# A change to a kernel

A Trainium2 kernel in Tile for eight cores. Each change is traced through the code before it is run; then its result is given, and at the end why.

## The inputs

From the reference program:

~~~python
kernel_name = 'mk_flamingo_gated_d2_seqx_r8_3d45a7'
~~~

The reference program's inputs, by name, type and shape, before any split over the cores:

~~~text
x: bfloat16 [8, 128, 512]
ctx_4096: bfloat16 [8, 128, 512]
mask_1x1xSxS2_ff0: bfloat16 [1, 1, 128, 128]
g_xattn: bfloat16 [2]
g_ffn: bfloat16 [2]
L0_ffn_W_base: bfloat16 [512, 512]
L0_ffn_b_base: bfloat16 [512]
L0_ffn_W_gate: bfloat16 [8, 512]
L0_ffn_A: bfloat16 [8, 16, 512]
L0_ffn_B: bfloat16 [8, 512, 16]
L1_xattn_Wq: bfloat16 [4096, 512]
L1_xattn_Wk: bfloat16 [1024, 512]
L1_xattn_Wv: bfloat16 [1024, 512]
L1_xattn_Wo: bfloat16 [512, 4096]
L1_xattn_q_norm_w: bfloat16 [128]
L1_xattn_k_norm_w: bfloat16 [128]
L1_ffn_lora_A: bfloat16 [8, 16, 512]
L1_ffn_lora_B: bfloat16 [8, 512, 16]
L1_ffn_W: bfloat16 [512, 512]
L1_ffn_bias: bfloat16 [512]
L1_ffn_lora_weights: bfloat16 [8]
~~~

## The kernel

This version passes the check below. Lines that stand in the diff are not repeated here, as marked.

~~~python
import numpy as np
import ml_dtypes
from concourse import mybir
BF = mybir.dt.bfloat16
F32 = mybir.dt.float32
ALU = mybir.AluOpType
ACT = mybir.ActivationFunctionType
AX = mybir.AxisListType
EPS = 1e-5
C8 = ("core_a", "core_b", "hbm")
RG = [list(range(8))]
def input_shard_spec():
    return {
        "x": (C8, None, None),
        "ctx_4096": (C8, None, None),
        "L0_ffn_W_base": (C8, None),
        "L0_ffn_W_gate": (C8, None),
        "L0_ffn_A": (C8, None, None),
        "L0_ffn_B": (None, C8, None),
        "L1_xattn_Wq": (C8, None),
        "L1_xattn_Wk": (C8, None),
        "L1_xattn_Wv": (C8, None),
        "L1_xattn_Wo": (None, C8),
        "L1_ffn_lora_B": (None, C8, None),
        "L1_ffn_W": (C8, None),
    }
def dft_tables():
    L, M = 128, 256
    t, s = np.arange(L), np.arange(M)
    T = {k: np.zeros((L, L)) for k in ("F1", "Fs", "C1", "C2", "VE1", "VE2", "VO1", "VO2", "WO", "IE1", "IE2", "IO1", "IO2")}
    ext = np.zeros((M, L))
    ext[s, np.minimum(s, L - 1)] = 1
    re = lambda f: np.cos(2 * np.pi * f * t / L)
    im = lambda f: -np.sin(2 * np.pi * f * t / L)
    rem = lambda f: np.cos(2 * np.pi * f * s / M) @ ext
    imm = lambda f: -np.sin(2 * np.pi * f * s / M) @ ext
    for k in range(64):
        fe, fo = 2 * k, 2 * k + 1
        z = 0.0 if k == 0 else 1.0
        w = 1.0 if k == 0 else 2.0
        T["F1"][:, k] = re(k)
        T["F1"][:, 64 + k] = re(64) if k == 0 else im(k)
        T["Fs"][:, k] = z * im(k)
        T["Fs"][:, 64 + k] = z * re(k)
        c, sn = np.cos(2 * np.pi * k * t / L), np.sin(2 * np.pi * k * t / L)
        T["C1"][k] = w / L * c
        T["C1"][64 + k] = np.cos(np.pi * t) / L if k == 0 else w / L * c
        T["C2"][k] = z * w / L * sn
        T["C2"][64 + k] = -z * w / L * sn
        T["VE1"][:, k] = rem(fe)
        T["VE1"][:, 64 + k] = rem(128) if k == 0 else imm(fe)
        T["VE2"][:, k] = z * imm(fe)
        T["VE2"][:, 64 + k] = z * rem(fe)
        T["VO1"][:, k] = rem(fo)
        T["VO1"][:, 64 + k] = imm(fo)
        T["VO2"][:, k] = imm(fo)
        T["VO2"][:, 64 + k] = rem(fo)
        T["WO"][:, k] = np.cos(2 * np.pi * fo * t / M)
        T["WO"][:, 64 + k] = -np.sin(2 * np.pi * fo * t / M)
        c, sn = np.cos(2 * np.pi * fe * t / M), np.sin(2 * np.pi * fe * t / M)
        T["IE1"][k] = w / M * c
        T["IE1"][64 + k] = np.cos(np.pi * t) / M if k == 0 else w / M * c
        T["IE2"][k] = -z * w / M * sn
        T["IE2"][64 + k] = z * w / M * sn
        c, sn = np.cos(2 * np.pi * fo * t / M), np.sin(2 * np.pi * fo * t / M)
        T["IO1"][k] = T["IO1"][64 + k] = 2 / M * c
# ... lines 67 to 72 stand in the diff
    T = dft_tables()
    table = np.concatenate([T[k] for k in ORDER], axis=1).astype(ml_dtypes.bfloat16)
    cdram = nc.inline_tensor(np.ascontiguousarray(table), name="cst_tables")
    out = outs[0]
    import contextlib
    es = contextlib.ExitStack()
    with es:
        sb = es.enter_context(tc.sbuf_pool(name="sb", bufs=1))
        wk = es.enter_context(tc.sbuf_pool(name="wk", bufs=2))
        ps = es.enter_context(tc.psum_pool(name="ps", bufs=1))
        def mm_tile(shape, dtype=F32, tag="bg", bufs=2):
            return ps.tile(shape, dtype, tag=tag, bufs=bufs, name=tag)
        ctxT_all = sb.tile([128, 8, 512], BF, name="ctxT_all")
        f0_all = sb.tile([128, 8, 388], BF, name="f0_all")
        f1_all = sb.tile([128, 8, 256], BF, name="f1_all")
        wq_all = [sb.tile([128, 8, 512], BF, name=f"wq_all{i}") for i in range(4)]
        wo_all = [sb.tile([128, 8, 512], BF, name=f"wo_all{i}") for i in range(4)]
        kT_all = sb.tile([128, 8, 128], BF, name="kT_all")
        v_all = sb.tile([128, 8, 128], BF, name="v_all")
        out_all = sb.tile([128, 8, 512], BF, name="out_all")
        shared = [ctxT_all, f0_all, f1_all, *wq_all, *wo_all, kT_all, v_all, out_all]
        cc = es.enter_context(tc.collective(replica_groups=RG, shared_outs=[s[:] for s in shared], sems=len(shared)))
        sems = {id(s): m for s, m in zip(shared, cc.sems)}
        def gather(dst, src):
            inc = cc.remote_dma_broadcast_einops(dst[:], src, remote_sem=sems[id(dst)], repeat="R p f -> S p R f")
            cc.wait_inc(sems[id(dst)], inc, acquire=[dst[:]])
        def a2a(dst, src):
            inc = cc.remote_dma_broadcast_einops(dst[:], src, remote_sem=sems[id(dst)], rearrange="R p S f -> S p R f")
            cc.wait_inc(sems[id(dst)], inc, acquire=[dst[:]])
        es.enter_context(tc.manual_schedule(engines={mybir.EngineType.PE, mybir.EngineType.DVE, mybir.EngineType.Activation, mybir.EngineType.Pool}))
        nc.scalar.preload_act_table_set("natural_log_exp_and_others")
        late = []
        I = {k: v[:] for k, v in ins.items()}
        def bcast(name):
            v = I[name].unsqueeze(0)
            return v.broadcast_to([128, v.shape[1]])
        def load(shape, name, src, eng, is_late=False):
            t = sb.tile(shape, BF, name=name)
            d = eng.dma_start(out=t[:], in_=src)
            if is_late:
                late.append((is_late, d))
            return t
        x = load([128, 512], "x", I["x"][0], nc.sync)
        ctx = load([128, 512], "ctx", I["ctx_4096"][0], nc.scalar)
        cst = sb.tile([128, len(ORDER), 128], BF, name="cst")
        cflat = cst[:].rearrange("p a b -> p (a b)")
        nc.sync.dma_start(out=cflat[:, 0:512], in_=cdram[:, 0:512])
        K = {k: cst[:, i, :] for i, k in enumerate(ORDER)}
        idt = sb.tile([128, 128], BF, name="idt")
        nc.gpsimd.memset(idt[:], 1.0)
        nc.gpsimd.affine_select(idt[:], idt[:], [[-1, 128]], ALU.is_equal, 0.0, base=0, channel_multiplier=1)
        ident = idt[:]
        epst = sb.tile([128, 1], F32, name="epst")
        nc.vector.memset(epst[:], EPS)
        onest = sb.tile([128, 128], BF, name="onest")
        nc.vector.memset(onest[:], 1.0)
        K["ones"] = onest[:]
        g4 = sb.tile([128, 4], BF, name="g4")
        nc.gpsimd.dma_start(out=g4[:, 0:2], in_=bcast("g_xattn"))
        nc.gpsimd.dma_start(out=g4[:, 2:4], in_=bcast("g_ffn"))
        f0r = sb.tile([81, 512], BF, name="f0r")
        nc.sync.dma_start(out=f0r[0:64, :], in_=I["L0_ffn_W_base"])
        nc.sync.dma_start(out=f0r[64:80, :], in_=I["L0_ffn_A"][0])
        nc.scalar.dma_start(out=f0r[80:81, :], in_=I["L0_ffn_W_gate"])
        b0 = load([64, 8, 16], "b0", I["L0_ffn_B"].rearrange("e o r -> o e r"), nc.scalar)
        nc.sync.dma_start(out=cflat[:, 512:], in_=cdram[:, 512:])
        wkr = load([128, 512], "wkr", I["L1_xattn_Wk"], nc.sync)
        wvr = load([128, 512], "wvr", I["L1_xattn_Wv"], nc.sync)
        qkn = sb.tile([128, 2], BF, name="qkn")
        nc.gpsimd.dma_start(out=qkn[:, 0:1], in_=I["L1_xattn_q_norm_w"].unsqueeze(1))
        nc.gpsimd.dma_start(out=qkn[:, 1:2], in_=I["L1_xattn_k_norm_w"].unsqueeze(1))
        wq = load([128, 4, 512], "wq", I["L1_xattn_Wq"].rearrange("(h p) d -> p h d", p=128), nc.sync, True)
        wo = load([128, 4, 512], "wo", I["L1_xattn_Wo"].rearrange("(c p) f -> p c f", p=128), nc.sync, 2)
        bias0 = load([128, 512], "bias0", bcast("L0_ffn_b_base"), nc.sync, 2)
        mask = load([128, 128], "mask", I["mask_1x1xSxS2_ff0"][0, 0], nc.sync, 2)
        a1 = load([128, 512], "a1", I["L1_ffn_lora_A"].rearrange("n r d -> (n r) d"), nc.sync, 2)
        w1r = load([64, 512], "w1r", I["L1_ffn_W"], nc.sync, 2)
        b1 = load([64, 8, 16], "b1", I["L1_ffn_lora_B"].rearrange("e o r -> o e r"), nc.sync, 2)
        cf = load([128, 1], "cf", I["L1_ffn_lora_weights"].unsqueeze(1).broadcast_to([8, 16]), nc.sync, 2)
        bias1 = load([128, 512], "bias1", bcast("L1_ffn_bias"), nc.sync, 2)
        def rsqrt_of(o, i, scale=1.0, bias=None):
            nc.scalar.activation(o, i, ACT.Ln, scale=scale, bias=epst[:, 0:1] if bias is None else bias)
            nc.scalar.activation(o, o, ACT.Exp, scale=-0.5)
        def stats(src):
            st = wk.tile([128, 6], F32, name="st")
            nc.vector.bn_stats(st[:], src)
            mv = wk.tile([128, 2], F32, name="mv")
            nc.vector.bn_aggr(mv[:], st[:])
            return mv
        def transposes(srcs, np_=128):
            tp = mm_tile([128, 4, 128], BF, tag="tr", bufs=1)
            for j, s_ in enumerate(srcs):
                nc.tensor.transpose(tp[:, j, 0:np_], s_, ident[0:np_, 0:np_])
            return tp
        def chunks(t, n=4):
            return [t[:, j * 128:(j + 1) * 128] for j in range(n)]
        B = {}
        def ctx_dft(n, f, tag, bufs):
            p_ = mm_tile([128, 512], tag=tag, bufs=bufs)
            nc.tensor.matmul(p_[:], K[f], ctx[:], start=True, stop=True)
            B[n] = sb.tile([128, 512], BF, name="s" + n)
            nc.scalar.copy(B[n][:], p_[:])
        def hold(level, after):
# ... lines 176 to 181 stand in the diff
        tp = transposes(chunks(ctx))
        mb = sb.tile([128, 1], BF, name="mb")
        nc.vector.tensor_copy(mb[:], mv[:, 0:1])
# ... lines 185 to 205 stand in the diff
            nc.scalar.activation(scr[:], src, ACT.Copy, accum_out=sm[:])
            nc.scalar.mul(sm[:], sm[:], -1.0 / 512)
            nc.scalar.activation(dst, src, ACT.Identity, bias=sm[:, 0:1])
# ... lines 209 to 226 stand in the diff
        nm = sb.tile([128, 4], F32, name="nm")
        for j in range(4):
# ... lines 229 to 276 stand in the diff
        nc.vector.reciprocal(tg[:], tg[:])
        nc.vector.tensor_scalar(tg[:], tg[:], -2.0, 1.0, ALU.mult, ALU.add)
        qk = sb.tile([128, 1], F32, name="qk")
        nc.vector.tensor_scalar(qk[:], qkn[:, 0:1], qkn[:, 1:2], 128.0 ** -0.5, ALU.mult, ALU.mult)
        at = mm_tile([128, 512], tag="acc", bufs=1)
        wpe = mm_tile([128, 512], tag="cr", bufs=3)
        nc.tensor.matmul(wpe[:], K["F1"], WT[:], start=True, stop=True)
        wpp = mm_tile([128, 512], tag="cr", bufs=3)
# ... lines 285 to 297 stand in the diff
        def ksq(hb):
            ksqs[hb] = wk.tile([128, 512], BF, name="ksq")
            nc.scalar.activation(ksqs[hb][:], kps[hb][:].rearrange("p a b -> p (a b)"), ACT.Square)
        def kssq(hb):
            sp = mm_tile([128, 512], tag="sm", bufs=1)
            nc.tensor.matmul(sp[:], K["ones"], ksqs[hb][:], start=True, stop=True)
            rks[hb] = wk.tile([128, 512], F32, name="rk")
            rsqrt_of(rks[hb][:], sp[:], scale=1.0 / 128)
        def kfin(hb):
            nc.vector.scalar_tensor_tensor(kT_m[:, 4 * hb:4 * hb + 4, :].rearrange("p a b -> p (a b)"), kps[hb][:].rearrange("p a b -> p (a b)"), qk[:, 0:1], rks[hb][:], ALU.mult, ALU.mult)
        vps = {}
        def pe_v0(hb, bs):
            if bs[0] == 0:
                vps[hb] = mm_tile([128, 4, 128])
            for b in bs:
                for j in range(4):
                    nc.tensor.matmul(vps[hb][:, b, :], ctxT_all[:, 4 * hb + b, j * 128:(j + 1) * 128], wvT[:, j, :], start=j == 0, stop=j == 3)
# ... lines 315 to 362 stand in the diff
        nc.vector.reciprocal(gs[:], gs[:])
        hw = sb.tile([128, 8, 16], BF, name="hw")
# ... lines 365 to 374 stand in the diff
        sx2 = sb.tile([128, 1], F32, name="sx2")
        nc.vector.scalar_tensor_tensor(x2[:], bp[:], sc0[:, 0:1], xpb[:], ALU.mult, ALU.add, accum_out=sx2[:])
        nc.vector.tensor_scalar(sx2[:], sx2[:], -1.0 / 512, None, ALU.mult)
# ... lines 378 to 386 stand in the diff
        x2T = sb.tile([128, 4, 128], BF, name="x2T")
        nc.vector.tensor_copy(x2T[:], tp[:])
        scr2 = wk.tile([128, 512], BF, name="scrx")
# ... lines 390 to 396 stand in the diff
        NG = len(G)
        st = [dict() for _ in G]
        def pe_q(g):
            i, h0, n = G[g]
            qp = st[g]["qp"] = mm_tile([128, n, 128])
# ... lines 402 to 415 stand in the diff
            for r in range(n):
                nc.tensor.matmul(sq[:, r:r + 1], st[g]["qs"][:, r, :], K["ones"][:, 0:1], start=True, stop=True)
            sp = st[g]["sp"] = mm_tile([128, n, 128], tag="cr", bufs=3)
            for r in range(n):
# ... lines 420 to 446 stand in the diff
            n = G[g][2]
            pt = st[g]["pt"] = mm_tile([128, n, 128], BF, tag="tr", bufs=1)
            for r in range(n):
# ... lines 450 to 466 stand in the diff
                nc.tensor.matmul(acc[:], st[g]["oT"][:, r, :], wo_all[i][:, h0 + r, :], start=g == 0 and r == 0, stop=g == NG - 1 and r == n - 1)
        f1st = {}
        def f1_c(which):
            n_, s_ = {"w1c": (64, w1r), "a1c": (128, a1)}[which]
            d_ = f1st[which] = sb.tile([n_, 512], BF, name=which)
            sm = wk.tile([n_, 1], F32, name="sm" + which)
# ... lines 473 to 552 stand in the diff
        om = sb.tile([128, 512], BF, name="om")
        nc.vector.scalar_tensor_tensor(om[:], op[:], rs3[:, 0:1], x3b[:], ALU.mult, ALU.add)
        gather(out_all, om[:])
        nc.sync.dma_start(out=out[:].rearrange("b t d -> t b d"), in_=out_all[:])
~~~

## The check

Each version is built for the chip and then run in the instruction-level simulator with its race detector on. The run must end, and the outputs must be finite and agree with the reference within bounds. A version can fail by a data race, a semaphore race, a deadlock, NaN or inf, wrong values, a read of memory that it has not written, or a refusal by the build. The simulator fills memory that was never written with NaN and refuses most reads of bytes that still belong to an earlier tile. Tile gives a tile its slot at its first write; tiles of one tag take their slots in the order in which the code first writes them, while other ready work may be reordered; a deadlock over slots is found when the kernel is built. The race detector takes semaphore waits and drains, with what follows from them, as order. Queue order serves between TensorE's matmuls and transposes, except in the row-tile case below; on another engine it does not order a compute instruction's write after an earlier compute instruction's read, whatever the distance. It also counts as data races, when nothing orders them, two engines on one PSUM bank and 32-partition quadrant, reads included; two matmuls from different row tiles of one tiling mode into one bank and quadrant; and two Pool instructions in which different Q7 cores both read or both write the same 16 partitions, the cores being counted from each operand's start partition. A wait on an engine's compute instruction covers its earlier compute instructions. Most reads of SBUF or PSUM bytes last written under another tensor's name are refused, padding included.

## Change 1, to the kernel above

~~~diff
--- before.py
+++ after.py
@@ -67,6 +67,60 @@
         T["IO2"][k] = -2 / M * sn
         T["IO2"][64 + k] = 2 / M * sn
     return T
+LAT = {("PE", "DVE"): 0.22, ("PE", "ACT"): 0.22, ("DVE", "PE"): 0.1, ("ACT", "PE"): 0.12, ("DVE", "ACT"): 0.15, ("ACT", "DVE"): 0.15, ("DVE", "POOL"): 0.25, ("POOL", "PE"): 0.15, ("ACT", "POOL"): 0.25}
+SLOTS = {"bg": 2, "cr": 3, "tr": 1, "sm": 1}
+def plan(groups, extra, ready, prefer=()):
+    ops = {}
+    def op(name, opts, deps=(), alloc=(), free=(), at=0.0):
+        ops[name] = dict(opts=opts, deps=list(deps), alloc=alloc, free=free, at=at)
+    for g, (i, h0, n) in enumerate(groups):
+        op(("q", g), [("PE", 0.24 * n)], alloc=("bg",), at=ready.get(("wq", i), 0.0))
+        op(("qT", g), [("ACT", 0.1 + 0.095 * n)], [("q", g)], free=("bg",))
+        op(("sq", g), [("DVE", 0.07 + 0.066 * n)], [("qT", g)])
+        op(("s", g), [("PE", 0.09 * n)], [("sq", g), ("qT", g)], alloc=("sm", "cr"), at=ready.get("k", 0.0))
+        op(("rq", g), [("ACT", 0.4)], [("s", g)], free=("sm",))
+        op(("stt", g), [("DVE", 0.22 + 0.4 * n)], [("s", g), ("rq", g)], free=("cr",))
+        op(("exp", g), [("ACT", 0.39 * n)], [("stt", g)])
+        fast = [("DVE", 0.12 + 0.165 * n)]
+        op(("pn", g), fast if g in prefer else [("POOL", 0.3 + 0.574 * n)], [("exp", g)])
+        op(("t", g), [("PE", 0.065 * n)], [("pn", g)], alloc=("tr",))
+        op(("pT", g), [("DVE", 0.07 + 0.066 * n)], [("t", g)], free=("tr",))
+        op(("v", g), [("PE", 0.065 * n)], [("pT", g)], alloc=("cr",), at=ready.get("v", 0.0))
+        op(("oT", g), [("ACT", 0.1 + 0.095 * n), ("DVE", 0.08 + 0.13 * n)], [("v", g)], free=("cr",))
+        op(("o", g), [("PE", 0.26 * n)], [("oT", g)], at=ready.get(("wo", i), 0.0))
+    for e in extra:
+        op(*e)
+    order, done, clock = [], {}, {}
+    slots = {k: [0.0] * n for k, n in SLOTS.items()}
+    held = {k: [] for k in SLOTS}
+    stage = {k: n for n, k in enumerate(("o", "oT", "v", "pT", "t", "pn", "exp", "stt", "rq", "s", "sq", "qT", "q"))}
+    todo = dict(ops)
+    while todo:
+        best = None
+        for name, o in todo.items():
+            if any(d not in done for d in o["deps"]):
+                continue
+            if any(len(held[a]) >= SLOTS[a] for a in o["alloc"]):
+                continue
+            if name[0] == "o" and name[1] > 0 and ("o", name[1] - 1) in todo:
+                continue
+            for e, dur in o["opts"]:
+                s = max([clock.get(e, 0.0), o["at"]] + [done[d][0] + (LAT.get((done[d][1], e), 0.1)) for d in o["deps"]] + [slots[a][0] + 0.1 for a in o["alloc"]])
+                key = (round(s, 2), name[1] if name[0] in stage else 50, stage.get(name[0], 50), s + dur)
+                if best is None or key < best[0]:
+                    best = (key, name, e, s, dur)
+        _, name, e, s, dur = best
+        o = todo.pop(name)
+        clock[e] = s + dur
+        done[name] = (s + dur, e)
+        for a in o["alloc"]:
+            slots[a].pop(0)
+            held[a].append(name)
+        for a in o["free"]:
+            held[a].pop(0)
+            slots[a].append(s + dur)
+        order.append((name, e, s, s + dur))
+    return order
 ORDER = ["F1", "Fs", "C1", "C2", "VE1", "VE2", "VO1", "VO2", "WO", "IE1", "IE2", "IO1", "IO2"]
 def kernel(tc, ins, outs):
     nc = tc.nc
@@ -176,6 +230,11 @@
             for l_, d_ in late:
                 if int(l_) == level:
                     tc.add_manual_dep(d_.ins, after.ins.name, mybir.DependencyInfo(mybir.DependencyClass.Sync, mybir.DependencyReason.DATA), reason="late load")
+        def spin(n, tag):
+            t_ = mm_tile([128, 512], tag=tag, bufs={"sm": 1, "cr": 3, "bg": 2}[tag])
+            for _ in range(n):
+                nc.tensor.matmul(t_[:, 0:128], onest[:], onest[:], start=True, stop=True)
+        spin(22, "sm")
         mv = stats(x[:])
         rs = wk.tile([128, 1], F32, name="rs")
         rsqrt_of(rs[:], mv[:, 1:2])
@@ -185,21 +244,21 @@
         Fr = sb.tile([128, 128], BF, name="Fr")
         nc.vector.tensor_scalar(Fr[:], K["F1"], rs[:, 0:1], None, ALU.mult)
         ctx_dft("B1", "F1", "cr", 3)
+        ctx_dft("B2", "Fs", "cr", 3)
         a0p = mm_tile([128, 512], tag="sm", bufs=1)
         nc.tensor.matmul(a0p[:, 0:1], Fr[:], mb[:], start=True, stop=True)
         A = mm_tile([128, 512], tag="cr", bufs=3)
         nc.tensor.matmul(A[:], Fr[:], x[:], start=True, stop=True)
         a0 = wk.tile([128, 1], F32, name="a0")
         nc.vector.tensor_copy(a0[:], a0p[:, 0:1])
-        ctx_dft("B2", "Fs", "cr", 3)
+        X1 = sb.tile([128, 512], BF, name="X1")
+        X2 = sb.tile([128, 512], BF, name="X2")
+        nc.vector.scalar_tensor_tensor(X1[:], A[:], a0[:, 0:1], B["B1"][:], ALU.subtract, ALU.mult)
+        nc.vector.scalar_tensor_tensor(X2[:], A[:], a0[:, 0:1], B["B2"][:], ALU.subtract, ALU.mult)
         ctxT_m = sb.tile([128, 512], BF, name="ctxT_m")
         ctc = nc.vector.tensor_copy(ctxT_m[:], tp[:].rearrange("p a b -> p (a b)"))
         hold(1, ctc)
         gather(ctxT_all, ctxT_m[:])
-        X1 = sb.tile([128, 512], BF, name="X1")
-        X2 = sb.tile([128, 512], BF, name="X2")
-        nc.vector.scalar_tensor_tensor(X1[:], A[:], a0[:, 0:1], B["B1"][:], ALU.subtract, ALU.mult)
-        nc.vector.scalar_tensor_tensor(X2[:], A[:], a0[:, 0:1], B["B2"][:], ALU.subtract, ALU.mult)
         def centre_act(dst, src, n, name):
             scr = sb.tile([n, 512], BF, name="scr" + name)
             sm = sb.tile([n, 1], F32, name="sm" + name)
@@ -209,18 +268,25 @@
         f0c = sb.tile([81, 512], BF, name="f0c")
         centre_act(f0c[:], f0r[:], 81, "f0")
         f0_m = sb.tile([128, 388], BF, name="f0_m")
-        tpb = mm_tile([128, 4, 128], BF, tag="sm", bufs=1)
+        tpb = mm_tile([128, 4, 128], BF, tag="acc", bufs=1)
         nc.tensor.transpose(tpb[:, 0, 0:64], b0[:].rearrange("o e r -> o (e r)"), ident[0:64, 0:64])
         cp = mm_tile([128, 4, 128], tag="cr", bufs=3)
         for j in range(4):
             nc.tensor.matmul(cp[:, j, :], X1[:, j * 128:(j + 1) * 128], K["C1"], start=j == 0, stop=False)
+        for j in range(4):
+            nc.tensor.matmul(cp[:, j, :], X2[:, j * 128:(j + 1) * 128], K["C2"], start=False, stop=j == 3)
         tp = transposes(chunks(f0c), 81)
-        for j in range(4):
-            nc.tensor.matmul(cp[:, j, :], X2[:, j * 128:(j + 1) * 128], K["C2"], start=False, stop=j == 3)
         nc.scalar.copy(f0_m[:, 324:388], tpb[:, 0, 0:64])
         f0e = nc.scalar.copy(f0_m[:, 0:324].rearrange("p (a b) -> p a b", a=4), tp[:, :, 0:81])
         hold(2, f0e)
         gather(f0_all, f0_m[:])
+        wkT = sb.tile([128, 4, 128], BF, name="wkT")
+        wvT = sb.tile([128, 4, 128], BF, name="wvT")
+        for d_, s_ in ((wkT, wkr), (wvT, wvr)):
+            tp = mm_tile([128, 4, 128], BF)
+            for j in range(4):
+                nc.tensor.transpose(tp[:, j, :], s_[:, j * 128:(j + 1) * 128], ident)
+            nc.scalar.copy(d_[:], tp[:])
         m9 = sb.tile([128, 4, 9], F32, name="m9")
         rep = sb.tile([128, 4, 128], F32, name="rep")
         ex = sb.tile([128, 4, 128], BF, name="ex")
@@ -229,48 +295,50 @@
             nc.vector.max(m9[:, j, 0:8], cp[:, j, :])
         nc.vector.tensor_scalar(nm[:], m9[:, :, 0], -1.0, None, ALU.mult)
         for j in range(4):
+            nc.scalar.activation(ex[:, j, :], cp[:, j, :], ACT.Exp, bias=nm[:, j:j + 1])
+        for j in range(4):
             nc.vector.match_replace(rep[:, j, :], m9[:, j, 0:8], cp[:, j, :], -3.0e38)
         nc.vector.tensor_reduce(m9[:, :, 8], rep[:], AX.X, ALU.max)
-        for j in range(4):
-            nc.scalar.activation(ex[:, j, :], cp[:, j, :], ACT.Exp, bias=nm[:, j:j + 1])
-        ctx_dft("VE1", "VE1", "bg", 2)
-        ctx_dft("VE2", "VE2", "bg", 2)
+        ctx_dft("VE1", "VE1", "cr", 3)
+        ctx_dft("VE2", "VE2", "cr", 3)
         dg = sb.tile([128, 4, 128], BF, name="dg")
         Wm = sb.tile([128, 4, 128], BF, name="Wm")
         s9 = sb.tile([128, 4], F32, name="s9")
         for j in range(4):
             nc.vector.scalar_tensor_tensor(Wm[:, j, :], cp[:, j, :], m9[:, j, 8:9], ex[:, j, :], ALU.is_ge, ALU.mult, accum_out=s9[:, j:j + 1])
         nc.vector.reciprocal(s9[:], s9[:])
-        for j in range(4):
-            nc.vector.tensor_scalar(dg[:, j, :], ident, s9[:, j:j + 1], None, ALU.mult)
-        wkT = sb.tile([128, 4, 128], BF, name="wkT")
-        wvT = sb.tile([128, 4, 128], BF, name="wvT")
-        tp = transposes(chunks(wkr))
-        nc.scalar.copy(wkT[:], tp[:])
-        ctx_dft("VO1", "VO1", "bg", 2)
-        ctx_dft("VO2", "VO2", "bg", 2)
+        ctx_dft("VO1", "VO1", "acc", 1)
+        for j in range(4):
+            if j < 2:
+                nc.vector.tensor_scalar(dg[:, j, :], ident, s9[:, j:j + 1], None, ALU.mult)
+            else:
+                nc.scalar.mul(dg[:, j, :], ident, s9[:, j:j + 1])
         kps = [mm_tile([128, 4, 128]) for _ in range(2)]
         def pe_k(hb, js):
             for j in js:
                 nc.tensor.matmul(kps[hb][:], wkT[:, j, :], ctxT_all[:, 4 * hb:4 * hb + 4, j * 128:(j + 1) * 128], start=j == 0, stop=j == 3)
-        def piece(dst, blocks, eng):
-            tp = transposes(blocks)
-            t_ = wk.tile([128, 512], BF, name="wT", bufs=8)
-            (nc.scalar.copy if eng == "act" else nc.vector.tensor_copy)(t_[:], tp[:].rearrange("p a b -> p (a b)"))
+        wTs = {}
+        def piece_t(dst, blocks):
+            wTs[id(dst)] = transposes(blocks)
+        def piece_e(dst, eng):
+            t_ = wk.tile([128, 512], BF, name="wT", bufs=5)
+            (nc.scalar.copy if eng == "ACT" else nc.vector.tensor_copy)(t_[:], wTs[id(dst)][:].rearrange("p a b -> p (a b)"))
             gather(dst, t_[:])
-        def wq_piece(i, eng):
-            piece(wq_all[i], [wq[:, i, j * 128:(j + 1) * 128] for j in range(4)], eng)
-        def wo_piece(h, eng):
-            piece(wo_all[h], [wo[:, c, h * 128:(h + 1) * 128] for c in range(4)], eng)
-        tp = transposes(chunks(wvr))
-        nc.scalar.copy(wvT[:], tp[:])
-        pe_k(0, (0,))
+        def wq_t(i):
+            piece_t(wq_all[i], [wq[:, i, j * 128:(j + 1) * 128] for j in range(4)])
+        def wo_t(h):
+            piece_t(wo_all[h], [wo[:, c, h * 128:(h + 1) * 128] for c in range(4)])
+        pe_k(0, (0, 1, 2, 3))
+        pe_k(1, (0,))
         wt = mm_tile([128, 4, 128], tag="cr", bufs=3)
         for j in range(4):
             nc.tensor.matmul(wt[:, j, :], Wm[:, j, :], dg[:, j, :], start=True, stop=True)
-        pe_k(0, (1,))
         WT = sb.tile([128, 512], BF, name="WT")
         nc.scalar.copy(WT[:], wt[:].rearrange("p a b -> p (a b)"))
+        wq_t(0)
+        piece_e(wq_all[0], "DVE")
+        pe_k(1, (1,))
+        ctx_dft("VO2", "VO2", "sm", 1)
         tg = sb.tile([128, 4], F32, name="tg")
         nc.scalar.activation(tg[:], g4[:], ACT.Exp, scale=2.0)
         nc.vector.tensor_scalar(tg[:], tg[:], 1.0, None, ALU.add)
@@ -285,13 +353,15 @@
         nc.tensor.matmul(wpp[:], K["WO"], WT[:], start=True, stop=True)
         wpo = sb.tile([128, 512], BF, name="wpo")
         nc.scalar.copy(wpo[:], wpp[:])
-        pe_k(0, (2, 3))
+        wpeb = sb.tile([128, 512], BF, name="wpeb")
         ys = []
-        for par, w_ in (("E", wpe), ("O", wpo)):
-            for q in ("1", "2"):
-                y = wk.tile([128, 512], BF, name="y", bufs=4)
-                nc.vector.tensor_tensor(y[:], w_[:], B["V" + par + q][:], ALU.mult)
-                ys.append((K["I" + par + q], y))
+        for w_, q in ((wpe, "E1"), (wpo, "O1"), (wpo, "O2"), (wpeb, "E2")):
+            y = wk.tile([128, 512], BF, name="y", bufs=4)
+            nc.vector.tensor_tensor(y[:], w_[:], B["V" + q][:], ALU.mult)
+            if q == "E1":
+                nc.scalar.copy(wpeb[:], wpe[:])
+            ys.append((K["I" + q], y))
+        pe_k(1, (2, 3))
         ksqs, rks = {}, {}
         kT_m = sb.tile([128, 8, 128], BF, name="kT_m")
         v_m = sb.tile([128, 8, 128], BF, name="v_m")
@@ -315,48 +385,49 @@
         def vfin(hb, eng):
             (nc.scalar.copy if eng == "act" else nc.vector.tensor_copy)(v_m[:, 4 * hb:4 * hb + 4, :], vps[hb][:])
         ksq(0)
-        wq_piece(0, "act")
-        for n in range(2):
-            nc.tensor.matmul(at[:], ys[n][0], ys[n][1][:], start=n == 0, stop=False)
+        wq_t(1)
         kssq(0)
-        for n in range(2, 4):
-            nc.tensor.matmul(at[:], ys[n][0], ys[n][1][:], start=False, stop=n == 3)
+        ksq(1)
+        for n in range(4):
+            nc.tensor.matmul(at[:], ys[n][0], ys[n][1][:], start=n == 0, stop=n == 3)
+        piece_e(wq_all[1], "ACT")
         xb = sb.tile([128, 512], BF, name="xb1")
         sx1 = sb.tile([128, 1], F32, name="sx1")
         nc.vector.scalar_tensor_tensor(xb[:], at[:], tg[:, 0:1], x[:], ALU.mult, ALU.add, accum_out=sx1[:])
-        pe_k(1, (0, 1))
         def act_rstd(name, src, s_):
-            nc.vector.tensor_scalar(s_[:], s_[:], -1.0 / 512, None, ALU.mult)
             scr = wk.tile([128, 512], BF, name="scrx")
             vs = sb.tile([128, 1], F32, name="vs" + name)
-            nc.scalar.activation(scr[:], src[:], ACT.Square, bias=s_[:, 0:1], accum_out=vs[:])
-            rsqrt_of(vs[:], vs[:], scale=1.0 / 512)
+            nc.scalar.activation(scr[:], src[:], ACT.Square, accum_out=vs[:])
+            eb = sb.tile([128, 1], F32, name="eb" + name)
+            nc.vector.scalar_tensor_tensor(eb[:], s_[:], -1.0 / 512 ** 2, s_[:], ALU.mult, ALU.mult)
+            nc.vector.tensor_scalar(eb[:], eb[:], EPS, None, ALU.add)
+            rsqrt_of(vs[:], vs[:], scale=1.0 / 512, bias=eb[:, 0:1])
             return vs
+        tp = mm_tile([128, 4, 128], BF, tag="cr", bufs=3)
+        for j in range(4):
+            nc.tensor.transpose(tp[:, j, :], xb[:, j * 128:(j + 1) * 128], ident)
         rs = act_rstd("1", xb, sx1)
-        tp = mm_tile([128, 4, 128], BF, tag="cr", bufs=3)
-        for j in range(4):
-            nc.tensor.transpose(tp[:, j, :], xb[:, j * 128:(j + 1) * 128], ident)
-        kfin(0)
         x1T = sb.tile([128, 4, 128], BF, name="x1T")
         nc.vector.tensor_copy(x1T[:], tp[:])
+        kssq(1)
+        kfin(0)
         xpb = sb.tile([128, 512], F32, name="xpb")
         nc.gpsimd.tensor_scalar(xpb[:], bias0[:], tg[:, 2:3], None, ALU.mult)
         nc.gpsimd.tensor_tensor(xpb[:], xpb[:], xb[:], ALU.add)
-        pe_k(1, (2,))
         hg = mm_tile([128, 8, 17], tag="cr", bufs=3)
         for j in range(4):
             nc.tensor.matmul(hg[:], x1T[:, j, :], f0_all[:, :, j * 81 + 64:j * 81 + 81], start=j == 0, stop=j == 3)
+        wq_t(2)
         g8 = wk.tile([128, 8], F32, name="g8")
         nc.vector.max(g8[:], hg[:, :, 16])
-        nb = wk.tile([128, 1], F32, name="nb")
-        nc.vector.tensor_scalar(nb[:], g8[:, 0:1], rs[:, 0:1], -1.0, ALU.mult, ALU.mult)
+        gl = wk.tile([128, 8], F32, name="gl")
+        nc.vector.tensor_scalar(gl[:], hg[:, :, 16], g8[:, 0:1], None, ALU.subtract)
         ge = wk.tile([128, 8], F32, name="ge")
-        nc.scalar.activation(ge[:], hg[:, :, 16], ACT.Exp, bias=nb[:, 0:1], scale=rs[:, 0:1])
+        nc.scalar.activation(ge[:], gl[:], ACT.Exp, scale=rs[:, 0:1])
         bp = mm_tile([128, 512], tag="acc", bufs=1)
         for j in range(4):
             nc.tensor.matmul(bp[:].rearrange("p (a b) -> p a b", a=8), x1T[:, j, :], f0_all[:, :, j * 81:j * 81 + 64], start=j == 0, stop=False)
-        pe_k(1, (3,))
-        ksq(1)
+        piece_e(wq_all[2], "ACT")
         gw = wk.tile([128, 8], F32, name="gw")
         gs = wk.tile([128, 1], F32, name="gs")
         nc.vector.scalar_tensor_tensor(gw[:], hg[:, :, 16], g8[:, 1:2], ge[:], ALU.is_ge, ALU.mult, accum_out=gs[:])
@@ -365,10 +436,15 @@
         nc.vector.scalar_tensor_tensor(hw[:], hg[:, :, 0:16], gs[:, 0:1], gw[:].unsqueeze(2).broadcast_to([128, 8, 16]), ALU.mult, ALU.mult)
         tp = mm_tile([128, 4, 128], BF, tag="cr", bufs=3)
         nc.tensor.transpose(tp[:, 0, :], hw[:].rearrange("p a b -> p (a b)"), ident)
-        kssq(1)
+        pe_v0(0, (0,))
+        kfin(1)
+        a2a(kT_all, kT_m[:])
         hwT = sb.tile([128, 128], BF, name="hwT")
         nc.vector.tensor_copy(hwT[:], tp[:, 0, :])
         nc.tensor.matmul(bp[:].rearrange("p (a b) -> p a b", a=8), hwT[:], f0_all[:, :, 324:388], start=False, stop=True)
+        pe_v0(0, (1, 2, 3))
+        vfin(0, "act")
+        pe_v0(1, (0, 1))
         sc0 = wk.tile([128, 1], F32, name="sc0")
         nc.vector.tensor_tensor(sc0[:], rs[:], tg[:, 2:3], ALU.mult)
         x2 = sb.tile([128, 512], F32, name="x2")
@@ -378,9 +454,6 @@
         xb2 = sb.tile([128, 512], BF, name="xb2")
         nc.vector.tensor_scalar(xb2[:, 0:256], x2[:, 0:256], sx2[:, 0:1], None, ALU.add)
         nc.scalar.activation(xb2[:, 256:512], x2[:, 256:512], ACT.Identity, bias=sx2[:, 0:1])
-        wq_piece(1, "act")
-        kfin(1)
-        a2a(kT_all, kT_m[:])
         tp = mm_tile([128, 4, 128], BF, tag="cr", bufs=3)
         for j in range(4):
             nc.tensor.transpose(tp[:, j, :], xb2[:, j * 128:(j + 1) * 128], ident)
@@ -390,7 +463,12 @@
         eps1 = sb.tile([128, 1], F32, name="eps1")
         nc.scalar.activation(scr2[:], xb2[:], ACT.Square, accum_out=eps1[:])
         nc.vector.tensor_scalar(eps1[:], eps1[:], EPS / 512, EPS * EPS, ALU.mult, ALU.add)
+        pe_v0(1, (2, 3))
+        vfin(1, "act")
+        a2a(v_all, v_m[:])
         x2b = sb.tile([128, 512], F32, name="x2b")
+        nc.gpsimd.tensor_scalar(x2b[:], bias1[:], tg[:, 3:4], None, ALU.mult)
+        nc.gpsimd.tensor_tensor(x2b[:], x2b[:], x2[:], ALU.add)
         acc = mm_tile([128, 512], tag="acc", bufs=1)
         G = [(i, 4 * hb, 4) for i in range(4) for hb in range(2)]
         G = G[:-1] + [(3, 4, 2), (3, 6, 2)]
@@ -402,14 +480,16 @@
             for r in range(n):
                 for j in range(4):
                     nc.tensor.matmul(qp[:, r, :], wq_all[i][:, h0 + r, j * 128:(j + 1) * 128], x2T[:, j, :], start=j == 0, stop=j == 3)
-        def dve_q(g):
-            n = G[g][2]
-            st[g]["qT"] = wk.tile([128, n, 128], BF, name="qT")
-            nc.vector.tensor_copy(st[g]["qT"][:], st[g]["qp"][:])
-        def act_sq(g):
-            n = G[g][2]
-            st[g]["qs"] = wk.tile([128, n, 128], BF, name="qs")
-            nc.scalar.activation(st[g]["qs"][:], st[g]["qp"][:], ACT.Square)
+        def evac(eng, d_, s_):
+            (nc.scalar.copy if eng == "ACT" else nc.vector.tensor_copy)(d_, s_)
+        def do_qT(g, eng):
+            n = G[g][2]
+            st[g]["qT"] = wk.tile([128, n, 128], BF, name="qT", bufs=3)
+            evac(eng, st[g]["qT"][:], st[g]["qp"][:])
+        def do_sq(g):
+            n = G[g][2]
+            st[g]["qs"] = wk.tile([128, n, 128], BF, name="qs", bufs=3)
+            nc.vector.tensor_tensor(st[g]["qs"][:], st[g]["qT"][:], st[g]["qT"][:], ALU.mult)
         def pe_s(g):
             i, h0, n = G[g]
             sq = st[g]["sq"] = mm_tile([128, 512], tag="sm", bufs=1)
@@ -420,27 +500,27 @@
                 nc.tensor.matmul(sp[:, r, :], st[g]["qT"][:, r, :], kT_all[:, h0 + r, :], start=True, stop=True)
         def act_rq(g):
             n = G[g][2]
-            rq = st[g]["rq"] = wk.tile([128, n], F32, name="rq")
+            rq = st[g]["rq"] = wk.tile([128, n], F32, name="rq", bufs=6)
             rsqrt_of(rq[:], st[g]["sq"][:, 0:n], scale=1.0 / 128, bias=eps1[:, 0:1])
         def dve_s(g):
             n = G[g][2]
-            s = st[g]["s"] = wk.tile([128, n, 128], F32, name="s")
+            s = st[g]["s"] = wk.tile([128, n, 128], F32, name="s", bufs=3)
             for r in range(n):
                 nc.vector.scalar_tensor_tensor(s[:, r, :], st[g]["sp"][:, r, :], st[g]["rq"][:, r:r + 1], mask[:], ALU.mult, ALU.add)
-            nx = st[g]["nx"] = wk.tile([128, n], F32, name="nx")
+            nx = st[g]["nx"] = wk.tile([128, n], F32, name="nx", bufs=6)
             nc.vector.tensor_reduce(nx[:], s[:], AX.X, ALU.max, negate=True)
         def act_exp(g):
             n = G[g][2]
-            p = st[g]["p"] = wk.tile([128, n, 128], BF, name="p")
-            den = st[g]["den"] = wk.tile([128, n], F32, name="den")
+            p = st[g]["p"] = wk.tile([128, n, 128], BF, name="p", bufs=4)
+            den = st[g]["den"] = wk.tile([128, n], F32, name="den", bufs=6)
             for r in range(n):
                 nc.scalar.activation(p[:, r, :], st[g]["s"][:, r, :], ACT.Exp, bias=st[g]["nx"][:, r:r + 1], accum_out=den[:, r:r + 1])
-        def norm(g):
-            n = G[g][2]
-            pn = st[g]["pn"] = wk.tile([128, n, 128], BF, name="pn")
-            rd = wk.tile([128, n], F32, name="rd")
+        def norm(g, eng):
+            n = G[g][2]
+            pn = st[g]["pn"] = wk.tile([128, n, 128], BF, name="pn", bufs=6)
+            rd = wk.tile([128, n], F32, name="rd", bufs=6)
             nc.vector.reciprocal(rd[:], st[g]["den"][:])
-            e_ = nc.gpsimd if g < NG - 3 else nc.vector
+            e_ = nc.gpsimd if eng == "POOL" else nc.vector
             for r in range(n):
                 e_.tensor_scalar(pn[:, r, :], st[g]["p"][:, r, :], rd[:, r:r + 1], None, ALU.mult)
         def pe_t(g):
@@ -450,17 +530,17 @@
                 nc.tensor.transpose(pt[:, r, :], st[g]["pn"][:, r, :], ident)
         def dve_t(g):
             n = G[g][2]
-            st[g]["pT"] = wk.tile([128, n, 128], BF, name="pT")
+            st[g]["pT"] = wk.tile([128, n, 128], BF, name="pT", bufs=3)
             nc.vector.tensor_copy(st[g]["pT"][:], st[g]["pt"][:])
         def pe_v(g):
             i, h0, n = G[g]
             ot = st[g]["ot"] = mm_tile([128, n, 128], tag="cr", bufs=3)
             for r in range(n):
                 nc.tensor.matmul(ot[:, r, :], v_all[:, h0 + r, :], st[g]["pT"][:, r, :], start=True, stop=True)
-        def act_v(g):
-            n = G[g][2]
-            st[g]["oT"] = wk.tile([128, n, 128], BF, name="oT")
-            nc.scalar.copy(st[g]["oT"][:], st[g]["ot"][:])
+        def do_v(g, eng):
+            n = G[g][2]
+            st[g]["oT"] = wk.tile([128, n, 128], BF, name="oT", bufs=3)
+            evac(eng, st[g]["oT"][:], st[g]["ot"][:])
         def pe_o(g):
             i, h0, n = G[g]
             for r in range(n):
@@ -473,80 +553,60 @@
             nc.vector.tensor_reduce(sm[:], s_[:], AX.X, ALU.add)
             nc.vector.tensor_scalar(sm[:], sm[:], -1.0 / 512, None, ALU.mult)
             nc.vector.tensor_scalar(d_[:], s_[:], sm[:, 0:1], None, ALU.add)
-        def f1_b():
-            tp = transposes([b1[:].rearrange("o e r -> o (e r)")], 64)
+        def f1_bt():
+            f1st["tp"] = transposes([b1[:].rearrange("o e r -> o (e r)")], 64)
+        def f1_be():
             cf2 = sb.tile([128, 1], F32, name="cf2")
             nc.vector.tensor_scalar(cf2[:], cf[:], 2.0, None, ALU.mult)
             b1T = f1st["b1T"] = sb.tile([128, 64], BF, name="b1T")
-            nc.vector.tensor_scalar(b1T[:], tp[:, 0, 0:64], cf2[:, 0:1], None, ALU.mult)
+            nc.vector.tensor_scalar(b1T[:], f1st["tp"][:, 0, 0:64], cf2[:, 0:1], None, ALU.mult)
         def f1_mm():
-            fp = mm_tile([128, 4, 64], tag="cr", bufs=3)
+            fp = f1st["fp"] = mm_tile([128, 4, 64], tag="cr", bufs=3)
             for j in range(4):
                 nc.tensor.matmul(fp[:, j, :], f1st["a1c"][:, j * 128:(j + 1) * 128], f1st["b1T"][:], start=True, stop=False)
                 nc.tensor.matmul(fp[:, j, :], f1st["w1c"][:, j * 128:(j + 1) * 128], ident[0:64, 0:64], start=False, stop=True)
+        def f1_e():
             f1_m = sb.tile([128, 256], BF, name="f1_m")
-            nc.scalar.copy(f1_m[:], fp[:].rearrange("p a b -> p (a b)"))
+            nc.scalar.copy(f1_m[:], f1st["fp"][:].rearrange("p a b -> p (a b)"))
             gather(f1_all, f1_m[:])
-        def on(f, g):
-            if 0 <= g < NG:
-                f(g)
-        def lag(it, normal, short):
-            return [g for g in range(NG) if it == g + (short if g >= NG - 3 else normal)]
-        for it in range(NG + 5):
-            on(pe_s, it - 1)
-            on(act_rq, it - 1)
-            if it == 0:
-                f1_c("w1c")
-                pe_q(0)
-                act_sq(0)
-                dve_q(0)
-                pe_v0(0, (0, 1, 2, 3))
-                vfin(0, "act")
-                pe_v0(1, (0, 1, 2, 3))
-                vfin(1, "act")
-                a2a(v_all, v_m[:])
-                wq_piece(2, "act")
-                f1_c("a1c")
-                continue
-            on(act_exp, it - 2)
-            for g in lag(it, 4, 3):
-                pe_t(g)
-                dve_t(g)
-            on(dve_s, it - 1)
-            on(pe_q, it)
-            for g in lag(it, 4, 3):
-                pe_v(g)
-            on(act_sq, it)
-            on(dve_q, it)
-            for g in lag(it, 4, 3):
-                act_v(g)
-            for g in lag(it, 5, 4):
-                pe_o(g)
-            on(norm, it - 2)
-            if it == 1:
-                wo_piece(0, "act")
-                wq_piece(3, "act")
-                nc.gpsimd.tensor_scalar(x2b[:], bias1[:], tg[:, 3:4], None, ALU.mult)
-                nc.gpsimd.tensor_tensor(x2b[:], x2b[:], x2[:], ALU.add)
-            if it == 2:
-                wo_piece(1, "dve")
-                wo_piece(2, "dve")
-            if it == 3:
-                wo_piece(3, "dve")
-                f1_b()
-                f1_mm()
+        extra = []
+        for name, at_ in (("wo0", 0.5), ("wq3", 1.0), ("wo1", 3.0), ("wo2", 5.0), ("wo3", 7.0)):
+            extra.append((("pt", name), [("PE", 0.26)], (), ("tr",), (), at_))
+            extra.append((("pe", name), [("ACT", 0.48), ("DVE", 0.34)], (("pt", name),), (), ("tr",), at_))
+        extra += [
+            (("f1", "w1c"), [("DVE", 1.3)], (), (), (), 0.0),
+            (("f1", "a1c"), [("DVE", 1.3)], (("f1", "w1c"),), (), (), 0.0),
+            (("f1", "bt"), [("PE", 0.1)], (), ("tr",), (), 8.0),
+            (("f1", "be"), [("DVE", 0.3)], (("f1", "bt"),), (), ("tr",), 8.0),
+            (("f1", "mm"), [("PE", 0.7)], (("f1", "be"), ("f1", "a1c")), ("cr",), (), 8.0),
+            (("f1", "e"), [("ACT", 0.27)], (("f1", "mm"),), (), ("cr",), 8.0),
+        ]
+        ready = {("wq", 2): 2.0, ("wq", 3): 8.0, "k": 1.0, "v": 5.0, ("wo", 0): 6.0, ("wo", 1): 12.0, ("wo", 2): 15.0, ("wo", 3): 18.0}
+        dst = {f"wo{i}": wo_all[i] for i in range(4)}
+        dst.update({f"wq{i}": wq_all[i] for i in range(4)})
+        run = {
+            "q": lambda g, e: pe_q(g), "qT": do_qT, "sq": lambda g, e: do_sq(g), "s": lambda g, e: pe_s(g),
+            "rq": lambda g, e: act_rq(g), "stt": lambda g, e: dve_s(g), "exp": lambda g, e: act_exp(g), "pn": norm,
+            "t": lambda g, e: pe_t(g), "pT": lambda g, e: dve_t(g), "v": lambda g, e: pe_v(g), "oT": do_v, "o": lambda g, e: pe_o(g),
+            "pt": lambda n, e: (wq_t if n[1] == "q" else wo_t)(int(n[2])), "pe": lambda n, e: piece_e(dst[n], e),
+            "f1": lambda n, e: {"w1c": lambda: f1_c(n), "a1c": lambda: f1_c(n), "bt": f1_bt, "be": f1_be, "mm": f1_mm, "e": f1_e}[n](),
+        }
+        for (kind, arg), eng, t0, t1 in plan(G, extra, ready, (3, 6, NG - 1)):
+            run[kind](arg, eng)
         xb3 = sb.tile([128, 512], BF, name="xb3")
         sx3 = sb.tile([128, 1], F32, name="sx3")
         nc.vector.scalar_tensor_tensor(xb3[:], acc[:], tg[:, 1:2], x2[:], ALU.mult, ALU.add, accum_out=sx3[:])
         rs3 = act_rstd("3", xb3, sx3)
         x3b = sb.tile([128, 512], F32, name="x3b")
         nc.vector.scalar_tensor_tensor(x3b[:], acc[:], tg[:, 1:2], x2b[:], ALU.mult, ALU.add)
+        spin(8, "bg")
         tp = mm_tile([128, 4, 128], BF, tag="cr", bufs=3)
         for j in range(4):
             nc.tensor.transpose(tp[:, j, :], xb3[:, j * 128:(j + 1) * 128], ident)
         x3T = sb.tile([128, 4, 128], BF, name="x3T")
         nc.vector.tensor_copy(x3T[:], tp[:])
         nc.vector.tensor_tensor(rs3[:], rs3[:], tg[:, 3:4], ALU.mult)
+        spin(5, "bg")
         op = mm_tile([128, 512], tag="cr", bufs=3)
         for j in range(4):
             nc.tensor.matmul(op[:].rearrange("p (a b) -> p a b", a=8), x3T[:, j, :], f1_all[:, :, j * 64:(j + 1) * 64], start=j == 0, stop=j == 3)
~~~

### Trace

1. Hunks in order.
 - `LAT`, `SLOTS`, `plan`: a host-side list scheduler over tags bg 2, cr 3, tr 1, sm 1.
 - `spin`: matmuls into tag sm or bg.
 - Front end: B2 (tag cr) comes before A, X1/X2 come before `ctc`, and `tpb` moves from sm to acc.
 - `cp` sums all of C1, then all of C2. The wkT/wvT transposes use bg.
 - `ex` comes before `rep`. VE1/VE2 use cr, VO1 acc, VO2 sm. Half of `dg` goes to ACT.
 - `piece` splits into `piece_t`/`piece_e`, with wT bufs 8→5.
 - `ys` is reordered with `wpeb`; `act_rstd` uses sum of squares; the gate uses `gl`.
 - pe_v0/vfin and `x2b` move earlier.
 - The attention helpers get `bufs` and engine arguments. The `it` loop becomes the order that `plan` returns.
 - Tail: two spins.

2. PSUM total: bg 2 + cr 3 + tr 1 + sm 1 + acc 1 = 8 banks of 2 KiB. The spin tile is [128, 512] F32, one bank. `onest` is set by `nc.vector.memset(onest[:], 1.0)` before `spin(22, "sm")`. Nobody reads the spin result, and `a0p` takes the sm slot after it.

3. Front-end slots. Tag cr is written in the order B1, B2, A, cp. The fourth waits for the ACT copy of B1, which depends on ctx and `K["F1"]`, both loaded earlier. `tr` holds the ctx transposes until `ctc`, which now follows X1 and X2 on DVE; those need A, a0, B1 and B2, all earlier on PE. The f0c transposes come after. No cycle. `tpb` on acc is freed by its ACT copy before VO1, and VO1's copy precedes `at`.

4. `cp` bits: only j=0 of C1 has `start`, the other columns find clear bits and overwrite, and C2 adds. The bank has no other open group, so the sum is unchanged.

5. `ys`: pairs (E1, wpe), (O1, wpo), (O2, wpo), (E2, wpeb) against `B["V"+q]` and `K["I"+q]`. Each table keeps its partner, and `wpeb` is written before the fourth product reads it.

6. `act_rstd`: Ln's input is vs/512 + eb, with eb = −(s/512)² + EPS, the same variance. `gl` times rs equals the old scale-and-bias form. Both agree.

7. kps and vps on bg. vps[0] needs kfin(0), traced earlier. vps[1] needs kfin(1), traced before hwT, whose inputs from kssq(1) are also earlier. No cycle.

8. wT at 5 buffers: eight pieces, so the sixth reuses a slot whose broadcast must have been read. The Trainium skill does not say how that send is tracked, so this stays unsettled.

9. Now the attention order. The old loop traced `wq_piece(3, "act")` at it == 1 and `pe_q(6)` at it == 6. In the new code `pe_q(6)` reads `wq_all[i]` with G[6] = (3, 0, 4), that is wq_all[3]. Question: does `plan` put ("pe","wq3") before ("q",6)? The q op has no deps: `op(("q", g), [("PE", 0.24 * n)], alloc=("bg",), at=ready.get(("wq", i), 0.0))`. Only `("wq", 3): 8.0`, a guessed time, separates them. The schedule has to be run.

10. Start of the run; the key is (start, g or 50 for extras).
 - w1c: DVE 0–1.3.
 - q0: PE 0.1–1.06 (slot 0.0 + 0.1).
 - At 1.06, q1 (key 1) beats ("pt","wo0") (key 50): 1.06–2.02.
 - qT0: ACT 1.28–1.76. a1c: DVE 1.4–2.7.
 - q2: slot ready 1.86, starts 2.02, again beats pt: to 2.98.
 - qT1: 2.24–2.72. sq0: 2.70–3.03.
 - q3: 2.98–3.94. sq1: 3.03–3.37. qT2: 3.20–3.68. sq2: 3.83–4.16.
 - s0: ties q4 and pt at 3.94 and wins: to 4.30.

11. Middle.
 - qT3: 4.16–4.64, after s0, so the three qT buffers suffice here.
 - q4: 4.30–5.26. rq0: 4.64–5.04. sq3: 4.79–5.12.
 - stt0: DVE 5.19–7.01.
 - s1: 5.26–5.62. qT4: 5.48–5.96. q5: 5.62–6.58. rq1: 5.96–6.36.
 - s2: 6.58–6.94, ahead of pt. qT5: ACT 6.80–7.28.
 - ("pt","wo0") gets PE at last: 6.94–7.20. It takes the only tr slot, so `held["tr"]` has length 1.

12. What follows.
 - stt1: DVE 7.01–8.83.
 - exp0 and rq2 both can start on ACT at 7.28; exp0 (g 0) wins: 7.28–8.84.
 - ("pe","wo0") can now start on ACT at 8.84 or on DVE at 8.83. It could have started at 7.42 on ACT, but exp0 at 7.28 was picked first.
 - ("pt","wq3") is skipped by `len(held[a]) >= SLOTS[a]` until ("pe","wo0") is emitted.
 - s3 is skipped, since sm is held until rq2 (8.84).
 - q6: bg is empty, PE clock 7.20, `at` 8.0, so it starts at 8.0. Every other candidate starts at 8.83 or later.

13. So ("q", 6) is emitted before ("pe","wo0"), hence before ("pt","wq3") and `gather(wq_all[3], ...)`. The margin is 0.83, so rounding does not change it. `run["q"]` calls `pe_q(6)` with `wq_all[3][:, h0 + r, ...]` as stationary operand.

14. Does anything else write wq_all[3] earlier? It is a bufs=1 tile of pool sb, written only by the broadcast in `gather` reached from `piece_e(dst["wq3"], ...)`. The earlier pieces name wq_all[0], [1] and [2]. The `acquire=[dst[:]]` wait of the wq3 gather is traced after the read, so Tile cannot place it before the matmul: dependencies follow the traced accesses. PE keeps the traced order under `manual_schedule`.

15. The remaining places: o(g) reads wo_all, and pe wo0 comes near 8.83, before o(0) can follow exp0 and pn0. `f1_e` similarly precedes the tail. `x2b` is written on Pool after `x2`, with bias1 loaded by name.

16. Weighing: the q6 read of unwritten wq_all[3] is fixed by the host arithmetic and met on every schedule. The wT reuse is only possible and later. NaN in the scores would follow, and a peer's late broadcast would also be unordered with the read, but the read of never-written memory is expected to be caught first.

Verdict before the run: it reads memory that it has not written, or goes out of bounds (chance of passing: 5 in 100).

### Result

The version read memory that it had not written, or went out of bounds.

~~~text
concourse.bass_interp.WorkerFailure: Worker process crashed during simulation: 1 (exit code 1), 2 (exit code 1), 3 (exit code 1), 5 (exit code 1), 7 (exit code 1), 8 (exit code 1)
Worker 1 raised RuntimeError: Attempt to read data for sbuf tensor wq_all3_109 (id: 12) accessed memory that's uninitialized
(The other workers' errors are in this exception's `raised`, and on stderr.)
~~~

## Trying a fix

Steps 9 and 13 found it: the uninitialised sbuf tensor wq_all3_109 (id 12), reported by worker 1, is wq_all[3], read by pe_q(6) because ("q", 6) lacks a dependency on ("pe", "wq3"). Op "o" has the same gap for wo_all, and priority 50 starves the pieces behind the single tr slot.

~~~diff
--- before.py
+++ after.py
@@ -75,5 +75,5 @@
         ops[name] = dict(opts=opts, deps=list(deps), alloc=alloc, free=free, at=at)
     for g, (i, h0, n) in enumerate(groups):
-        op(("q", g), [("PE", 0.24 * n)], alloc=("bg",), at=ready.get(("wq", i), 0.0))
+        op(("q", g), [("PE", 0.24 * n)], [("pe", "wq3")] if i == 3 else (), alloc=("bg",), at=ready.get(("wq", i), 0.0))
         op(("qT", g), [("ACT", 0.1 + 0.095 * n)], [("q", g)], free=("bg",))
         op(("sq", g), [("DVE", 0.07 + 0.066 * n)], [("qT", g)])
@@ -88,5 +88,5 @@
         op(("v", g), [("PE", 0.065 * n)], [("pT", g)], alloc=("cr",), at=ready.get("v", 0.0))
         op(("oT", g), [("ACT", 0.1 + 0.095 * n), ("DVE", 0.08 + 0.13 * n)], [("v", g)], free=("cr",))
-        op(("o", g), [("PE", 0.26 * n)], [("oT", g)], at=ready.get(("wo", i), 0.0))
+        op(("o", g), [("PE", 0.26 * n)], [("oT", g), ("pe", f"wo{i}")], at=ready.get(("wo", i), 0.0))
     for e in extra:
         op(*e)
@@ -107,5 +107,5 @@
             for e, dur in o["opts"]:
                 s = max([clock.get(e, 0.0), o["at"]] + [done[d][0] + (LAT.get((done[d][1], e), 0.1)) for d in o["deps"]] + [slots[a][0] + 0.1 for a in o["alloc"]])
-                key = (round(s, 2), name[1] if name[0] in stage else 50, stage.get(name[0], 50), s + dur)
+                key = (round(s, 2), name[1] if name[0] in stage else -1, stage.get(name[0], 50), s + dur)
                 if best is None or key < best[0]:
                     best = (key, name, e, s, dur)
~~~

The dependencies put every gather of wq_all[3] and wo_all before its readers. With priority -1, recounting plan places ("pe", "wq3") at 3.72 and ("pe", "wo3") at 10.60, before o0 at 13.27. Priority matters: with 50, o2 could wait while oT5 asks for the third oT slot, a deadlock. The recount finds each reused SBUF slot read earlier in the order. Another hidden fault is the main risk. Chance of passing: 77 in 100.

The patched version passed the check.

The pass confirms the patch as a whole; the patched version was not run on a chip. It cures the fault, since each gather is now emitted before its readers. No run tested the priority line alone, nor the deadlock forecast for 50. It also lets the `f1` ops win ties in start time. Left to mend: `plan` models no SBUF slots such as `oT`, so their order rests on the guessed times.

## Why change 1 failed

The deciding rule is that of `cc.wait_inc`: as called here it executes nothing itself, and of this core's reads and writes of the `acquire=` buffer only those that are traced after it wait for the count. Before the change, tracing `wq_piece(3, "act")` at `it == 1` and `pe_q(6)` at `it == 6` protected the read.

A chip would be harmed too: by the code, the matmul takes weights whose delivery nothing orders before it.

The trace in hindsight. Steps 9 to 14 decided it.

Step 12, "Every other candidate starts at 8.83 or later", is false: ("q", 7) and ("q", 8), also on `wq_all[3]`, could start at 8.0 and lose only on the group number.

Step 15, "pe wo0 comes near 8.83", is false: `sq` of group 4 takes DVE at 8.83 and `rq` of group 2 takes ACT at 8.84, both ahead of key 50. Its order before o(0) holds because `t` of group 0 needs the same `tr` slot. `wo1` to `wo3` went unchecked there.

Step 8's doubt about five `wT` buffers led to no failure: the patched version keeps five, sends all eight pieces and passed the check.

To carry over. When a hand-written loop becomes a computed emission order, check that each consumer of a gathered buffer is always emitted after the op that issues the gather, by a dependency in the plan or by something else that fixes the order. A guessed ready time fixes nothing, and of the reads and writes of the gathered buffer `wait_inc` guards only those traced after it.
